# A change to a kernel

A Trainium2 kernel in raw Bass. Each change is traced through the code before it is run; then its result is given, and at the end why.

## The inputs

The reference program's inputs, by name, type and shape:

~~~text
x: float32 [128, 128, 128]
adj: float32 [128, 128, 128]
L0_gnn_epsilon: float32 []
L0_gnn_W1: float32 [128, 512]
L0_gnn_b1: float32 [512]
L0_gnn_rms_weight: float32 [512]
L0_gnn_W2: float32 [512, 128]
L0_gnn_b2: float32 [128]
L0_ffn_gate_w: float32 [128, 16]
L0_ffn_gate_b: float32 [16]
L0_ffn_w1: float32 [16, 128, 256]
L0_ffn_b1: float32 [16, 256]
L0_ffn_w2: float32 [16, 256, 128]
L0_ffn_b2: float32 [16, 128]
L0_ffn_gamma: float32 [128]
L0_ffn_beta: float32 [128]
~~~

## The kernel

This version passes the check below. Parts that the changes do not touch are left out, as marked.

~~~python
import concourse.bass as bass
from concourse import mybir
from contextlib import ExitStack
P = 128
NB = 128
GB = 4
NG = NB // GB
D = 128
H = 512
HC = H // P
E = 16
TOPK = 2
F = 256
FC = F // P
TOK = NB * P
ROW = D + 4
TILE = 256
TH = TILE // P
CAP = TOK + TILE
RING = 3
RING2 = 6
NT = TOK * TOPK // TILE + E - 1
CAP_T = CAP // TILE
FIRST = 8
CUTS = tuple(range(4, 26, 3))
FULL_AT = 29
NS = len(CUTS) + 2
MIX_FROM = 43
MIX_TURNS = 5
MIXED = RING * (3 + MIX_TURNS)
NQ = NS * E
WROW = F + FC * D + FC
SKIP = 1 << 20
LN_EPS = 1e-5
RMS_EPS = 1e-6
def gnn_moe(nc, x, adj_t, eps, w1, b1, rms_w, w2, b2, gate_w, gate_b, w_exp, b2_exp, gamma, beta, out):
    fp32, bf16, i32, u32 = mybir.dt.float32, mybir.dt.bfloat16, mybir.dt.int32, mybir.dt.uint32
    ALU, ACT, AX = mybir.AluOpType, mybir.ActivationFunctionType, mybir.AxisListType
    dispatched = nc.dram_tensor("dispatched", [(E + 1) * CAP, ROW], fp32, kind="Internal").ap()
    combined = nc.dram_tensor("combined", [TOK * TOPK, D], fp32, kind="Internal").ap()
    r_row = nc.dram_tensor("r_row", [RING, GB, P], fp32, kind="Internal").ap()
    b2_split = nc.dram_tensor("b2_split", [3, E * D], bf16, kind="Internal").ap()
    combined_by_node = combined.rearrange("(n b k) d -> n b k d", n=P, k=TOPK)
    ctx = ExitStack()
    with ctx:
        def sb(name, shape, dt=fp32):
            return ctx.enter_context(nc.sbuf_tensor(name, shape, dt))
        def sem(name):
            return ctx.enter_context(nc.semaphore(name))
        def ring_of(name, n):
            return [sem(f"{name}{k}") for k in range(n)]
        ident = sb("ident", [P, P])
        eps_ident = sb("eps_ident", [P, P])
        ones_f = sb("ones_f", [P, 1])
        ones_b = sb("ones_b", [P, P], bf16)
        before = sb("before", [P, P], bf16)
        iota_e = sb("iota_e", [P, E], i32)
        base_i = sb("base_i", [P, E], i32)
        base_e = sb("base_e", [P, E])
        iota_ti = sb("iota_ti", [P, 2], i32)
        iota_t = sb("iota_t", [P, 2])
        eps_sb = sb("eps_sb", [P, 1])
        w1_sb = sb("w1_sb", [P, H])
        w2_sb = sb("w2_sb", [P, HC, D])
        b1_sb = sb("b1_sb", [P, HC])
        rms_sb = sb("rms_sb", [P, HC])
        b2_sb = sb("b2_sb", [P, D])
        b2e_sb = sb("b2e_sb", [E, D])
        b2e_rest = sb("b2e_rest", [E, 2, D])
        b2e_part = sb("b2e_part", [E, 3, D], bf16)
        b2e = sb("b2e", [3, E * D], bf16)
        ln_eps = sb("ln_eps", [P, 1])
        ln_eps4 = sb("ln_eps4", [P, 1])
        rms_eps = sb("rms_eps", [P, 1])
        w1t_sb = sb("w1t_sb", [P, HC, D])
        gram = sb("gram", [P, D])
        cross = sb("cross", [P, 1])
        b1_sq = sb("b1_sq", [P, HC])
        b1_sum = sb("b1_sum", [P, 1])
        b1_norm = sb("b1_norm", [P, 1])
        gw_sb = sb("gw_sb", [P, E])
        gw2_sb = sb("gw2_sb", [P, E])
        gb_sb = sb("gb_sb", [P, E])
        gamma_sb = sb("gamma_sb", [P, D])
        beta_sb = sb("beta_sb", [P, D])
        xs = sb("xs", [P, NB, D])
        adj_sb = sb("adj_sb", [P, RING, GB, P])
        bn = sb("bn", [P, 2, RING, GB, 3])
        msv = sb("msv", [P, RING, GB])
        sd = sb("sd", [P, 3, RING, GB])
        rs = sb("rs", [P, 3, RING, GB])
        nb = sb("nb", [P, 2, RING, GB])
        xn = sb("xn", [P, RING, GB, D])
        agg = sb("agg", [P, RING, GB * P])
        work = sb("work", [P, RING, HC, GB * P])
# ... lines 96 to 121 left out
        iota_ef = sb("iota_ef", [P, E])
        f_m = sb("f_m", [1, 2, FIRST, E])
        f_s = sb("f_s", [1, 2, FIRST])
        f_r = sb("f_r", [1, FIRST])
        first_table = sb("first_table", [1, FIRST, 2], i32)
        room = work[:, :, :, :].rearrange("p a b c -> p (a b c)")
        t_m = sb("t_m", [P, 2, 2, NQ])
        t_s = sb("t_s", [P, 2, 2])
        t_r = sb("t_r", [P, 2])
        t_c = sb("t_c", [P, 2, 2])
        table = sb("table", [1, NT, 2], i32)
        pad_row = sb("pad_row", [1, E], i32)
        pad = sb("pad", [P, TH, ROW])
# ... lines 135 to 140 left out
        tout = sb("tout", [P, RING2, TH, D])
        moe = sb("moe", [P, RING, GB, TOPK, D])
        n3 = room[:, 0:RING * GB * D].rearrange("p (k j d) -> p k j d", k=RING, j=GB)
        g3 = xn
        o3 = agg[:].rearrange("p k (j d) -> p k j d", d=D)
        bank = [ctx.enter_context(nc.psum_tensor(f"bank{k}", [P, 512], fp32)) for k in range(8)]
        h_ps, agg_ps, out_ps, q_ps, misc_ps = bank[0:4], bank[4], bank[5], bank[6], bank[7]
# ... lines 148 to 203 left out
        slot_done = sem("slot_done")
        dest_done = sem("dest_done")
        scattered = ring_of("scattered", RING)
        tot_done = sem("tot_done")
        tab = sem("tab")
        cols_done = sem("cols_done")
        rows_done = sem("rows_done")
        table_done = sem("table_done")
        b2_cut = sem("b2_cut")
        b2_moved = sem("b2_moved")
        b2_in = sem("b2_in")
        hist_done = sem("hist_done")
        past_done = sem("past_done")
        cleared = sem("cleared")
        first_done = sem("first_done")
        pad_done = sem("pad_done")
        padded = sem("padded")
        tin_in = ring_of("tin_in", RING2)
        wts_in = ring_of("wts_in", RING2)
        t_tr = sem("t_tr")
        t_ut = sem("t_ut")
        t_h = sem("t_h")
        t_relu = sem("t_relu")
        t_gate = sem("t_gate")
        t_o = sem("t_o")
        beta_in = sem("beta_in")
        t_out = sem("t_out")
        t_scat = ring_of("t_scat", RING2)
        moe_in = ring_of("moe_in", RING)
        p_y = sem("p_y")
        p_sum = sem("p_sum")
        p_bn = sem("p_bn")
        p_sd = sem("p_sd")
        p_rs = sem("p_rs")
        p_nb = sem("p_nb")
        p_n = sem("p_n")
        p_g = sem("p_g")
        p_o = sem("p_o")
        stored = ring_of("stored", RING)
        def count(i, n, per=1, each=RING):
            return per * n if i is None else i * (per * each) + per * n
        def has(i, g, n=NG):
            return i is not None or 0 <= g < n
        def pipeline(eng, step, first, lead, turns, last, each=RING):
            for t in range(first, lead):
                step(None, t)
            with eng.Fori(0, turns) as i:
                for k in range(each):
                    step(i, lead + k)
            for t in range(lead + turns * each, last):
                step(None, t)
        P1 = (-7, 7, (NG - 7 - 7) // RING, NG + 3)
        P2 = (-1, 7, (NB - 2) // RING2, NT + 1)
        def summed_by_dve(i, g):
            return i is not None or g < MIXED
        def y_of(i, g, k):
            return moe[:, k, :, 0, :] if summed_by_dve(i, g) else y_ps[k].rearrange("p (j d) -> p j d", d=D)
        def tiles_and_groups(eng, tile_step, post_step, first):
            def mixed(i, t, g):
                for k in range(RING * GB):
                    tile_step(i, t + k, 2)
                    if k % GB == GB - 1:
                        post_step(i, g + k // GB)
            pipeline(eng, tile_step, first, 7, (MIX_FROM - 7) // RING2, MIX_FROM, RING2)
            span = RING * GB
            mixed(None, MIX_FROM, -2)
            mixed(None, MIX_FROM + span, RING - 2)
            with eng.Fori(0, MIX_TURNS) as i:
                mixed(i, MIX_FROM + 2 * span, 2 * RING - 2)
            mixed(None, MIX_FROM + (2 + MIX_TURNS) * span, (2 + MIX_TURNS) * RING - 2)
            for t in range(MIX_FROM + (3 + MIX_TURNS) * span, NT + 1):
                tile_step(None, t)
            for t in range(MIXED - 2, NG + 3):
                post_step(None, t)
        N_MADE = 6
        N_MADE2 = 16
        def pad_rows(r):
            return dispatched[bass.ds(r, TILE), :].rearrange("(p a) w -> p a w", a=TH)
        block = ctx.enter_context(nc.Block())
        @block.sync
        def _(sp):
            sp.dma_start(w1_sb[:], w1).then_inc(w1_in, 16)
            sp.dma_start(b1_sb[:], b1).then_inc(w1_in, 16)
            def step(i, t):
                g = t + 7
                if has(i, g):
                    k = g % RING
                    if g >= RING:
                        sp.wait_ge(bn_done[0], count(i, g - RING + 1))
                    b = count(i, g, GB)
                    sp.dma_start(xs[:, bass.ds(b, GB), :], x[:, bass.ds(b, GB), :]).then_inc(x_in[k], 16)
                g = t + 5
                if has(i, g):
                    k = g % RING
                    if g >= RING:
                        sp.wait_ge(agg_done, count(i, g - RING + 1))
                    sp.dma_start(adj_sb[:, k], adj_t[:, bass.ds(count(i, g, GB), GB), :]).then_inc(adj_in[k], 16)
                g = t + 1
                if has(i, g):
                    k = g % RING
                    sp.wait_ge(rb_out, count(i, g + 1))
                    sp.dma_start(r_row[k], rms_r[:, k, :]).then_inc(r_moved[k], 16)
                    sp.wait_ge(r_moved[k], count(i, g // RING + 1, 16, 1))
                    sp.dma_start(rms_b[:, k], r_row[k].rearrange("j n -> (j n)").partition_broadcast(P))\
                        .then_inc(rb_in[k], 16)
                if i is None and t == -5:
                    sp.dma_start(w2_sb[:], w2).then_inc(mid_in, 16)
            pipeline(sp, step, *P1)
            sp.wait_ge(b2_cut, 1)
            sp.dma_start(b2_split.rearrange("k (e d) -> e k d", d=D), b2e_part[:]).then_inc(b2_moved, 16)
            sp.wait_ge(b2_moved, 16)
            sp.dma_start(b2e[:], b2_split).then_inc(b2_in, 16)
            sp.wait_ge(made2, N_MADE2)
            sp.dma_start(pad_rows(E * CAP), pad[:]).then_inc(padded, 16)
            def tile_step(i, t, m=1, entries=table):
                n = t + 4
                if has(i, n, NT):
                    k = n % RING2
                    at = count(i, n, 1, RING2 * m)
                    _, (r, w) = nc.values_load_multi_w_load_instructions(
                        entries[0:1, bass.ds(at, 1), :].rearrange("p t q -> p (t q)"),
                        engines=[mybir.EngineType.SP], min_val=0, max_val=E * CAP)
                    w = nc.s_assert_within(w, 0, (E - 1) * P)
                    if n >= RING2:
                        sp.wait_ge(t_out, count(i, n - RING2 + 1, 1, RING2 * m))
                    sp.dma_start(tin[:, k], dispatched[bass.ds(r, TILE), :].rearrange("(a p) w -> p a w", p=P))\
                        .then_inc(tin_in[k], 16)
                    sp.dma_start(wts[:, k], w_exp[bass.ds(w, P), :]).then_inc(wts_in[k], 16)
            sp.wait_ge(first_done, 1)
            for k in range(RING):
                sp.wait_ge(scattered[k], 16 * GB * TOPK * len(range(k, FULL_AT, RING)))
            for n in range(RING2):
                tile_step(None, n - 4, entries=first_table)
            sp.wait_ge(pad_done, 1)
            _, starts = nc.values_load_multi_w_load_instructions(
                pad_row[0:1, 0:E // 2], engines=[mybir.EngineType.SP], min_val=0, max_val=E * CAP)
            for r in starts:
                sp.dma_start(pad_rows(r), pad[:]).then_inc(padded, 16)
            for n in range(RING2, FIRST):
                tile_step(None, n - 4, entries=first_table)
            sp.wait_ge(padded, 16 * (E + 1))
            sp.wait_ge(table_done, 1)
            for k in range(RING):
                sp.wait_ge(scattered[k], 16 * GB * TOPK * len(range(k, NG, RING)))
            def post_step(i, t):
                g = t + 2
                if has(i, g):
                    k = g % RING
                    if i is None and g - RING >= MIXED:
                        sp.wait_ge(p_y, g - RING - MIXED + 1)
                    elif g >= RING:
                        sp.wait_ge(p_n, count(i, g - RING + 1))
                    if i is None and g == MIXED:
                        for q in range(RING2):
                            sp.wait_ge(t_scat[q], 16 * TH * len(range(q, NT, RING2)))
                    elif g < MIXED:
                        tiles = GB * (g // RING * RING + CUTS[0]) + E - 1 + FIRST
                        sp.wait_ge(t_out, count(i, tiles + RING2, 1, RING * GB))
                    sp.dma_start(moe[:, k], combined_by_node[:, bass.ds(count(i, g, GB), GB)])\
                        .then_inc(moe_in[k], 16)
                g = t - 3
                if has(i, g):
                    k = g % RING
                    sp.wait_ge(p_o, count(i, g + 1))
                    sp.dma_start(out[:, bass.ds(count(i, g, GB), GB), :], o3[:, k]).then_inc(stored[k], 16)
            tiles_and_groups(sp, tile_step, post_step, FIRST - 4)
            for k in range(RING):
                sp.wait_ge(stored[k], 16 * len(range(k, NG, RING)))
        @block.gpsimd
        def _(pool):
            nc.gpsimd.memset(ident[:], 0.0).then_inc(ini, 1)
            nc.gpsimd.memset(ln_eps[:], LN_EPS).then_inc(made, 1)
            nc.gpsimd.memset(ln_eps4[:], 4 * LN_EPS).then_inc(made, 1)
            nc.gpsimd.memset(rms_eps[:], RMS_EPS).then_inc(made, 1)
            nc.gpsimd.memset(ones_f[:], 1.0).then_inc(made, 1)
            pool.wait_ge(ini, 1)
            nc.gpsimd.affine_select(out=ident[:], in_=ident[:], compare_op=ALU.not_equal, fill=1.0, base=0,
                                    pattern=[[-1, P]], channel_multiplier=1).then_inc(made, 1)
            nc.gpsimd.memset(ones_b[:], 1.0).then_inc(made, 1)
            nc.gpsimd.memset(before[:], 1.0).then_inc(ini2, 1)
            nc.gpsimd.memset(rows[:], 0.0).then_inc(ini2, 1)
            nc.gpsimd.memset(pad[:], 0.0).then_inc(ini2, 1)
            nc.gpsimd.memset(carry[:, 0], 0.0).then_inc(made2, 1)
            nc.gpsimd.iota(iota_e[:], pattern=[[1, E]], base=0, channel_multiplier=0).then_inc(made2, 1)
            nc.gpsimd.iota(base_i[:], pattern=[[CAP, E]], base=0, channel_multiplier=0).then_inc(made2, 1)
            nc.gpsimd.iota(iota_ti[:], pattern=[[P, 2]], base=0, channel_multiplier=1).then_inc(made2, 1)
            pool.wait_ge(ini2, 3)
            nc.gpsimd.affine_select(out=before[:], in_=before[:], compare_op=ALU.is_gt, fill=0.0, base=0,
                                    pattern=[[1, P]], channel_multiplier=-1).then_inc(made2, 1)
            for values, full, back in ((cap_t[:], CAP_T, (1 - E) * CAP_T), (jump[:, 1], 1, 1 - E)):
                nc.gpsimd.memset(values[:, :, 0:E - 1], float(full)).then_inc(made2, 1)
                nc.gpsimd.memset(values[:, 0:NS - 1, E - 1:E], float(back)).then_inc(made2, 1)
                nc.gpsimd.memset(values[:, NS - 1:NS, E - 1:E], float(full)).then_inc(made2, 1)
            for k in range(RING):
                nc.gpsimd.iota(rows[:, k, :, :, D:D + 1].bitcast(i32).rearrange("p b c o -> p (b c) o"),
                               pattern=[[1, GB * TOPK], [1, 1]], base=(k - RING) * GB * TOPK,
                               channel_multiplier=NB * TOPK).then_inc(made2, 1)
            nc.gpsimd.iota(pad[:, :, D:D + 1].bitcast(i32), pattern=[[0, TH], [0, 1]], base=SKIP,
                           channel_multiplier=0).then_inc(made2, 1)
            nc.gpsimd.memset(hot[:], 0.0).then_inc(made2, 1)
            pool.wait_ge(made2, N_MADE2)
            def step(i, t):
                g = t - 3
                if has(i, g):
                    k = g % RING
                    pool.wait_ge(slot_done, count(i, g + 1))
                    pool.wait_ge(dest_done, count(i, g + 1))
                    pool.wait_ge(tanh_done, count(i, g + 1))
                    pool.nop(nofuse=True)
                    for n in range(GB * TOPK):
                        nc.gpsimd.indirect_dma_start(
                            dispatched, bass.IndirectOffsetOnAxis(slot_i[:, k, n:n + 1], 0),
                            rows[:, k, n // TOPK, n % TOPK, :], None).then_inc(scattered[k], 16)
            pipeline(pool, step, *P1)
            def tile_step(i, t, m=1):
                n = t - 1
                if has(i, n, NT):
                    k = n % RING2
                    pool.wait_ge(t_out, count(i, n + 1, 1, RING2 * m))
                    pool.nop(nofuse=True)
                    for a in range(TH):
                        nc.gpsimd.indirect_dma_start(
                            combined, bass.IndirectOffsetOnAxis(tdest[:, k, a:a + 1], 0),
                            tout[:, k, a, :], None, bounds_check=TOK * TOPK - 1, oob_is_err=False)\
                            .then_inc(t_scat[k], 16)
            pipeline(pool, tile_step, *P2, RING2)
        @block.tensor
        def _(pe):
            pe.wait_ge(w1_in, 32)
            pe.wait_ge(made, N_MADE)
# ... lines 434 to 446 left out
            def step(i, t):
                def hidden(c):
                    if t >= 1:
                        pe.wait_ge(z_done, count(i, HC * (t - 1) + c + 1, 1, RING * HC))
                    nc.tensor.matmul(h_ps[c][:, :], w1_sb[:, c * P:(c + 1) * P], agg[:, t % RING],
                                     start=True, stop=True).then_inc(h_done, 1)
                def out_layer(g, graphs):
                    for j in graphs:
                        for c in range(HC):
                            last = nc.tensor.matmul(out_ps[:, j * D:(j + 1) * D],
                                                    work[:, g % RING, c, j * P:(j + 1) * P], w2_sb[:, c, :],
                                                    start=(c == 0), stop=(c == HC - 1))
                    return last
# ... lines 460 to 464 left out
                if has(i, g):
                    if i is None and g == 0:
                        pe.wait_ge(mid_in, 16 * 4)
                    pe.wait_ge(s_done, count(i, HC * (g + 1), 1, RING * HC))
# ... lines 469 to 472 left out
                if has(i, g):
                    k = g % RING
                    if i is None and g == 0:
                        pe.wait_ge(made2, N_MADE2)
                    pe.wait_ge(cnt_done, count(i, g + 1))
# ... lines 478 to 541 left out
                if has(i, g):
                    if i is None and g == 0:
                        pe.wait_ge(gw2_made, 1)
                    pe.wait_ge(ut_out, count(i, g + 1))
# ... lines 546 to 548 left out
                    last.then_inc(lg_done, 1)
                if i is None and t == NG - 1:
                    pe.wait_ge(hist_done, NS - 1)
                    pe.wait_ge(ms_out, NG)
                    for j in range(GB):
                        last = nc.tensor.matmul(q_ps[:, 0:(NS - 1) * E].rearrange("p (s e) -> p s e", e=E), ones_b[:],
                                                hist[:, :, j, :], start=(j == 0), stop=(j == GB - 1))
                    last.then_inc(past_done, 1)
            pipeline(pe, step, *P1)
            pe.wait_ge(carry_done, NG)
            pe.wait_ge(slote_done, NG)
            pe.wait_ge(ms_out, NG)
            for j in range(GB):
                last = nc.tensor.matmul(misc_ps[:, 0:E], ones_b[:], carry[:, NG % RING, j, :],
                                        start=(j == 0), stop=(j == GB - 1))
            last.then_inc(tot_done, 1)
# ... lines 565 to 570 left out
            def tile_step(i, t, m=1):
                n = t - 1
                if has(i, n, NT):
                    e = pe.value_load(table[0:1, bass.ds(count(i, n, 1, RING2 * m), 1), 1], min_val=0,
                                      max_val=(E - 1) * D)
                n = t + 1
                if has(i, n, NT):
                    k = n % RING2
                    pe.wait_ge(tin_in[k], count(i, n // RING2 + 1, 16, m))
                    if n >= 1:
                        pe.wait_ge(t_ut, count(i, n, 1, RING2 * m))
                    for a in range(TH):
                        last = nc.tensor.transpose(tut_ps[:, a * P:(a + 1) * P], tin[:, k, a, 0:D],
                                                   ident[:])
                    last.then_inc(t_tr, 1)
                n = t
                if has(i, n, NT):
                    k = n % RING2
                    pe.wait_ge(wts_in[k], count(i, n // RING2 + 1, 16, m))
                    pe.wait_ge(t_ut, count(i, n + 1, 1, RING2 * m))
                    if n >= 2:
                        pe.wait_ge(t_relu, count(i, n - 1, 1, RING2 * m))
                    for c in range(FC):
                        last = nc.tensor.matmul(hid_ps[n % 2][:, c * TILE:(c + 1) * TILE],
                                                wts[:, k, c * P:(c + 1) * P], tut[:, n % 2, :],
                                                start=True, stop=True)
                    last.then_inc(t_h, 1)
                n = t - 1
                if has(i, n, NT):
                    k = n % RING2
                    pe.wait_ge(t_relu, count(i, n + 1, 1, RING2 * m))
                    if n >= 2:
                        pe.wait_ge(t_out, count(i, n - 1, 1, RING2 * m))
                    nc.tensor.matmul(exp_ps[n % 2][:, 0:TH * D].rearrange("p (a d) -> p a d", d=D), ones_b[0:3, :],
                                     b2e[0:3, bass.ds(e, D)].unsqueeze(1).broadcast_to([3, TH, D]),
                                     start=True, stop=False)
                    for a in range(TH):
                        for c in range(FC):
                            last = nc.tensor.matmul(exp_ps[n % 2][:, a * D:(a + 1) * D],
                                                    hid[:, n % 2, c, a * P:(a + 1) * P],
                                                    wts[:, k, F + c * D:F + (c + 1) * D],
                                                    start=False, stop=(a == TH - 1 and c == FC - 1))
                    last.then_inc(t_o, 1)
            pe.wait_ge(x1_done, NG)
            pe.wait_ge(table_done, 1)
            pe.wait_ge(b2_in, 16)
            def post_step(i, t):
                g = t
                if i is None and MIXED <= g < NG:
                    k = g % RING
                    pe.wait_ge(moe_in[k], count(i, g // RING + 1, 16, 1))
                    if g - RING >= MIXED:
                        pe.wait_ge(p_n, g - RING + 1)
                    nc.tensor.matmul(y_ps[k][:, :], ident[:], moe[:, k, :, 0, :], start=True, stop=False)
                    nc.tensor.matmul(y_ps[k][:, :], ident[:], moe[:, k, :, 1, :], start=False, stop=True)\
                        .then_inc(p_y, 1)
            tiles_and_groups(pe, tile_step, post_step, -1)
        @block.scalar
        def _(act):
# ... lines 630 to 639 left out
            def step(i, t):
# ... lines 641 to 662 left out
                if has(i, g):
                    k = g % RING
                    if i is None and g == 0:
                        act.wait_ge(made2, N_MADE2)
                    if g >= RING:
# ... lines 668 to 670 left out
                    for j in range(GB):
                        last = nc.scalar.activation(
                            rows[:, k, j, :, 0:D],
                            xs[:, bass.ds(count(i, g, GB) + j, 1), :].broadcast_to([P, TOPK, D]),
                            ACT.Identity, bias=nb[:, 1, k, j:j + 1], scale=rs[:, 1, k, j:j + 1])
                    last.then_inc(u_done, 1)
# ... lines 677 to 681 left out
                if has(i, g):
                    k = g % RING
                    act.wait_ge(nb_done[0], count(i, g + 1))
                    if g >= RING:
                        act.wait_ge(agg_done, count(i, g - RING + 1))
                    act.nop(nofuse=True)
                    for j in range(GB):
                        last = nc.scalar.activation(
                            xn[:, k, j, :],
                            xs[:, bass.ds(count(i, g, GB) + j, 1), :].rearrange("p o d -> p (o d)"),
                            ACT.Identity, bias=nb[:, 0, k, j:j + 1], scale=rs[:, 0, k, j:j + 1])
                    last.then_inc(xn_done, 1)
                g = t - 2
                if has(i, g):
                    act.wait_ge(ut_done, count(i, g + 1))
                    nc.scalar.activation(ut[:], misc_ps[:, :], ACT.Copy).then_inc(ut_out, 1)
                def half_gap(g):
                    act.wait_ge(gap_done, count(i, g + 1))
                    gap = rows[:, g % RING, :, :, D + 1:D + 2].rearrange("p j c o -> p (j c o)")
                    nc.scalar.activation(gap, gap, ACT.Tanh, scale=0.5).then_inc(tanh_done, 1)
                if not has(i, t) and has(i, t - 3):
                    half_gap(t - 3)
                g = t
                if has(i, g):
                    for c in range(HC):
                        act.wait_ge(z_done, count(i, HC * g + c + 1, 1, RING * HC))
                        z = work[:, g % RING, c, :]
                        nc.scalar.activation(z, z, ACT.Silu, scale=rms_sb[:, c:c + 1]).then_inc(s_done, 1)
                        if c == 0 and has(i, t - 3):
                            half_gap(t - 3)
            pipeline(act, step, *P1)
            act.wait_ge(pad_done, 1)
            _, starts = nc.values_load_multi_w_load_instructions(
                pad_row[0:1, E // 2:E], engines=[mybir.EngineType.Activation], min_val=0, max_val=E * CAP)
            for r in starts:
                act.dma_start(pad_rows(r), pad[:]).then_inc(padded, 16)
            def tile_step(i, t, m=1):
                n = t
                if has(i, n, NT):
                    k = n % RING2
                    if n >= 2:
                        act.wait_ge(t_o, count(i, n - 1, 1, RING2 * m))
                    act.wait_ge(t_h, count(i, n + 1, 1, RING2 * m))
                    for c in range(FC):
                        last = nc.scalar.activation(
                            hid[:, n % 2, c, :], hid_ps[n % 2][:, c * TILE:(c + 1) * TILE], ACT.Relu,
                            bias=wts[:, k, F + FC * D + c:F + FC * D + c + 1], scale=2.0)
                    last.then_inc(t_relu, 1)
            def post_step(i, t):
                g = t - 1
                if has(i, g):
                    k = g % RING
                    if g >= RING:
                        act.wait_ge(p_g, count(i, g - RING + 1))
                    act.wait_ge(p_nb, count(i, g + 1))
                    act.nop(nofuse=True)
                    for j in range(GB):
                        last = nc.scalar.activation(n3[:, k, j, :], y_of(i, g, k)[:, j, :], ACT.Identity,
                                                    bias=nb[:, 0, k, j:j + 1], scale=rs[:, 0, k, j:j + 1])
                    last.then_inc(p_n, 1)
                g = t
                if has(i, g):
                    k = g % RING
                    act.wait_ge(p_bn, count(i, g + 1))
                    nc.scalar.activation(sd[:, 0, k, :], bn[:, 0, k, :, 2], ACT.Sqrt, bias=ln_eps[:, 0:1],
                                         scale=1.0 / D)\
                        .then_inc(p_sd, 1)
            tiles_and_groups(act, tile_step, post_step, -1)
        @block.vector
        def _(dve):
            n = [0]
            def link(ins):
                n[0] += 1
                ins.then_inc(tab, 1)
                dve.wait_ge(tab, n[0])
            def setup_gram():
                dve.wait_ge(w1_in, 32)
                nc.vector.tensor_tensor(b1_sq[:], b1_sb[:], b1_sb[:], ALU.mult).then_inc(gram_ev, 1)
                dve.wait_ge(gram_ev, 1)
                nc.vector.tensor_reduce(b1_sum[:], b1_sq[:], axis=AX.X, op=ALU.add).then_inc(gram_ev, 1)
                dve.wait_ge(gram_tr, 1)
                nc.vector.tensor_copy(w1t_sb[:].rearrange("p c d -> p (c d)"), h_ps[0][:, :]).then_inc(gram_ev, 1)
                dve.wait_ge(eps_in, 32)
                nc.vector.tensor_scalar(eps_ident[:], ident[:], eps_sb[:, 0:1], None, ALU.mult)\
                    .then_inc(eps_made, 1)
                dve.wait_ge(gram_mm, 1)
                nc.vector.tensor_copy(gram[:], h_ps[1][:, 0:D]).then_inc(gram_out, 1)
                nc.vector.tensor_scalar(cross[:], h_ps[2][:, 0:1], 2.0, None, ALU.mult).then_inc(gram_out, 1)
                nc.vector.tensor_copy(b1_norm[:], h_ps[3][:, 0:1]).then_inc(gram_out, 1)
                dve.wait_ge(eps_made, 1)
                dve.wait_ge(gram_out, 3)
            def setup_out():
                dve.wait_ge(mid_in, 16 * 4)
                nc.vector.tensor_scalar(gw2_sb[:], gw_sb[:], 2.0, None, ALU.mult).then_inc(gw2_made, 1)
            def setup_tiles():
                dve.wait_ge(made2, N_MADE2)
                dve.wait_ge(late_in, 16 * 3)
                link(nc.vector.tensor_copy(base_e[:], base_i[:]))
                link(nc.vector.tensor_copy(iota_t[:], iota_ti[:]))
                link(nc.vector.tensor_copy(iota_ef[:], iota_e[:]))
                link(nc.vector.tensor_copy(b2e_part[:, 0], b2e_sb[:]))
                link(nc.vector.tensor_tensor(b2e_rest[:, 0], b2e_sb[:], b2e_part[:, 0], ALU.subtract))
                link(nc.vector.tensor_copy(b2e_part[:, 1], b2e_rest[:, 0]))
                link(nc.vector.tensor_tensor(b2e_rest[:, 1], b2e_rest[:, 0], b2e_part[:, 1], ALU.subtract))
                nc.vector.tensor_copy(b2e_part[:, 2], b2e_rest[:, 1]).then_inc(b2_cut, 1)
            def tiles_of(totals, s, n, more):
                link(nc.vector.tensor_scalar(nt_i[:, 0, s:s + n, :], totals, float(more), None, ALU.add))
                link(nc.vector.tensor_single_scalar(nt_i[:, 1, s:s + n, :], nt_i[:, 0, s:s + n, :],
                                                    TILE.bit_length() - 1, op=ALU.arith_shift_right))
            def running_sum(s, n):
                for step in range(4):
                    a, b = run[:, step % 2, s:s + n, :], run[:, (step + 1) % 2, s:s + n, :]
                    link(nc.vector.tensor_tensor(b[:, :, E // 2:], a[:, :, E // 2:],
                                                 a[:, :, E // 2 - (1 << step):E // 2 + E - (1 << step)], ALU.add))
            flat = lambda a: a.rearrange("p s e -> p (s e)")
            def segments(s, n):
                link(nc.vector.tensor_tensor(run[:, 0, s:s + n, E // 2:], upto_t[:, s + 1:s + 1 + n, :],
                                             upto_t[:, s:s + n, :], ALU.subtract))
                running_sum(s, n)
                link(nc.vector.tensor_tensor(end_t[:, s:s + n, :], run[:, 0, s:s + n, E // 2:],
                                             sum_t[:, s:s + n].unsqueeze(2).broadcast_to([P, n, E]), ALU.add))
                link(nc.vector.tensor_tensor(flat(jump[:, 0, s:s + n]), flat(upto_t[:])[:, s * E + 1:(s + n) * E + 1],
                                             flat(upto_t[:])[:, (s + 1) * E:(s + n + 1) * E], ALU.subtract))
                link(nc.vector.tensor_tensor(jump[:, 0, s:s + n], jump[:, 0, s:s + n], cap_t[:, s:s + n], ALU.add))
            def first_tiles():
                dve.wait_ge(past_done, 1)
                past = q_ps[:, 0:(NS - 1) * E].rearrange("p (s e) -> p s e", e=E)
                tiles_of(past[:, 0:NS - 2], 0, NS - 2, TILE - 1)
                tiles_of(past[:, NS - 2:NS - 1], NS - 2, 1, 0)
                link(nc.vector.tensor_copy(nt_f[:], nt_i[:, 1, 0:NS - 1, :]))
                full = nt_f[:, NS - 2, :]
                link(nc.vector.tensor_copy(run[:, 0, NS - 1, E // 2:], full))
                running_sum(NS - 1, 1)
                link(nc.vector.scalar_tensor_tensor(out=fill[:], in0=full, scalar=float(FIRST),
                                                    in1=run[:, 0, NS - 1, E // 2:], op0=ALU.add, op1=ALU.subtract))
                link(nc.vector.scalar_tensor_tensor(out=upto_t[:, 1, :], in0=fill[:], scalar=0.0, in1=full,
# ... lines 818 to 821 left out
                segments(0, NS - 1)
                across = lambda a: a.unsqueeze(1).broadcast_to([1, FIRST, E])
                link(nc.vector.tensor_tensor(f_m[:, 0], across(end_t[0:1, 0, :]),
                                             iota_ef[0:1, 0:FIRST].unsqueeze(2).broadcast_to([1, FIRST, E]),
                                             ALU.is_le))
                link(nc.vector.tensor_tensor(f_m[:, 1], f_m[:, 0], across(jump[0:1, 0, 0, :]), ALU.mult))
                link(nc.vector.tensor_reduce(f_s[:], f_m[:], axis=AX.X, op=ALU.add))
                link(nc.vector.tensor_tensor(f_r[:], f_s[:, 1, :], iota_ef[0:1, 0:FIRST], ALU.add))
                link(nc.vector.tensor_scalar(first_table[:, :, 0], f_r[:], float(TILE), None, ALU.mult))
                nc.vector.tensor_scalar(first_table[:, :, 1], f_s[:, 0, :], float(P), None, ALU.mult)\
                    .then_inc(first_done, 1)
            def pair_statistics(ln, k, q, rows_of_two):
                return nc.vector.bn_stats(bn[:, ln, k, 2 * q:2 * q + 2, :].rearrange("p j s -> p (j s)"),
                                          rows_of_two.rearrange("p j d -> p d j"))
            def statistics(ln, i, g):
                for q in range(GB // 2):
                    last = pair_statistics(ln, g % RING, q, xs[:, bass.ds(count(i, g, GB) + 2 * q, 2), :])
                last.then_inc(bn_done[ln], 1)
            def scales(kind, i, g):
                k = g % RING
                dve.wait_ge(sd_done[kind], count(i, g + 1))
                nc.vector.reciprocal(rs[:, kind, k], sd[:, kind, k]).then_inc(rs_done[kind], 1)
            def offset(ln, i, g):
                k = g % RING
                dve.wait_ge(rs_done[ln], count(i, g + 1))
                nc.vector.scalar_tensor_tensor(out=nb[:, ln, k], in0=bn[:, ln, k, :, 1], scalar=-1.0,
                                               in1=rs[:, ln, k], op0=ALU.mult, op1=ALU.mult)\
                    .then_inc(nb_done[ln], 1)
            def step(i, t):
                if i is None and t == -4:
                    setup_gram()
                if i is None and t == -1:
                    setup_out()
                if i is None and t == 1:
                    setup_tiles()
                if i is None and t == 2:
                    nc.vector.memset(run[:], 0.0).then_inc(cleared, 1)
                    nc.vector.memset(upto_t[:, 0, :], 0.0).then_inc(cleared, 1)
# ... lines 860 to 910 left out
                if has(i, g):
# ... lines 912 to 927 left out
                    nc.vector.tensor_copy(slot_i[:, k, :], slot_f[:]).then_inc(slot_done, 1)
                    if (g + 1 in CUTS or g + 1 == FULL_AT) if i is None else g % RING == 0:
                        cut = NS - 2 if i is None and g + 1 == FULL_AT else count(i, (g - RING) // RING, 1, 1)
                        dve.wait_ge(carry_done, count(i, g + 1))
                        nc.vector.tensor_copy(hist[:, bass.ds(cut, 1)].rearrange("p s j e -> p (s j e)"),
                                              carry[:, (k + 1) % RING].rearrange("p j e -> p (j e)"))\
                            .then_inc(hist_done, 1)
# ... lines 935 to 950 left out
                if has(i, g):
                    xb = xs[:, bass.ds(count(i, g, GB), GB), :]
                    dve.wait_ge(xn_done, count(i, g + 1))
                    nc.vector.tensor_tensor(xb, xb, b2_sb[:, :].unsqueeze(1).broadcast_to([P, GB, D]), ALU.add)\
# ... lines 955 to 961 left out
                if has(i, g):
                    x1 = xs[:, bass.ds(count(i, g, GB), GB), :]
                    dve.wait_ge(xb_done, count(i, g + 1))
                    dve.wait_ge(out_done, count(i, g + 1))
# ... lines 966 to 971 left out
                if has(i, g):
                    dve.wait_ge(ms_done, count(i, g + 1))
                    nc.vector.tensor_scalar(msv[:, g % RING], q_ps[:, 0:GB], b1_norm[:, 0:1], 0.0,
                                            ALU.add, ALU.max).then_inc(ms_out, 1)
                if i is None and t == NG:
                    first_tiles()
            pipeline(dve, step, *P1)
# ... lines 979 to 994 left out
            dve.wait_ge(rows_done, 1)
            nc.vector.tensor_copy(table[:].rearrange("p t q -> p q t"), q_ps[0:1, :].rearrange("p (q t) -> p q t", q=2)[:, :, 0:NT])\
                .then_inc(table_done, 1)
            dve.wait_ge(u_done, NG)
            def tile_step(i, t, m=1):
                n = t + 1
                if has(i, n, NT):
                    dve.wait_ge(t_tr, count(i, n + 1, 1, RING2 * m))
                    if n >= 2:
                        dve.wait_ge(t_h, count(i, n - 1, 1, RING2 * m))
                    nc.vector.tensor_copy(tut[:, n % 2, :], tut_ps[:, 0:TILE]).then_inc(t_ut, 1)
                n = t - 1
                if has(i, n, NT):
                    k = n % RING2
                    nc.vector.tensor_scalar(gate[:, n % 2], tin[:, k, :, D + 1], 0.5, 0.5, ALU.mult, ALU.add)\
                        .then_inc(t_gate, 1)
                b = t - 7
                if has(i, b, NB):
                    row = xs[:, bass.ds(count(i, b, 1, RING2 * m), 1), :].rearrange("p o d -> p (o d)")
                    nc.vector.tensor_tensor(row, row, beta_sb[:], ALU.add).then_inc(beta_in, 1)
                if has(i, n, NT):
                    if n >= RING2:
                        dve.wait_ge(t_scat[k], count(i, n // RING2, 16 * TH, m))
                    nc.vector.tensor_copy(tdest[:, k], tin[:, k, :, D:D + 1].bitcast(i32)
                                          .rearrange("p a o -> p (a o)"))
                    dve.wait_ge(t_o, count(i, n + 1, 1, RING2 * m))
                    dve.wait_ge(t_gate, count(i, n + 1, 1, RING2 * m))
                    for a in range(TH):
                        last = nc.vector.scalar_tensor_tensor(
                            out=tout[:, k, a, :], in0=exp_ps[n % 2][:, a * D:(a + 1) * D],
                            scalar=gate[:, n % 2, a:a + 1], in1=tin[:, k, a, 0:D], op0=ALU.mult, op1=ALU.add)
                    last.then_inc(t_out, 1)
            def post_step(i, t):
                g = t - 1
                if has(i, g):
                    k = g % RING
                    dve.wait_ge(p_sd, count(i, g + 1))
                    nc.vector.reciprocal(rs[:, 0, k], sd[:, 0, k, :]).then_inc(p_rs, 1)
                g = t - 1
                if has(i, g):
                    k = g % RING
                    dve.wait_ge(p_rs, count(i, g + 1))
                    nc.vector.scalar_tensor_tensor(out=nb[:, 0, k], in0=bn[:, 0, k, :, 1], scalar=-1.0,
                                                   in1=rs[:, 0, k], op0=ALU.mult, op1=ALU.mult)\
                        .then_inc(p_nb, 1)
                g = t
                if has(i, g):
                    k = g % RING
                    if summed_by_dve(i, g):
                        dve.wait_ge(moe_in[k], count(i, g // RING + 1, 16, 1))
                        nc.vector.tensor_tensor(moe[:, k, :, 0, :], moe[:, k, :, 0, :], moe[:, k, :, 1, :],
                                                ALU.add).then_inc(p_sum, 1)
                        dve.wait_ge(p_sum, count(i, g + 1))
                    else:
                        dve.wait_ge(p_y, g - MIXED + 1)
                    dve.nop(nofuse=True)
                    for q in range(GB // 2):
                        last = pair_statistics(0, k, q, y_of(i, g, k)[:, 2 * q:2 * (q + 1), :])
                    last.then_inc(p_bn, 1)
                g = t - 2
                if has(i, g):
                    k = g % RING
                    dve.wait_ge(p_n, count(i, g + 1))
                    nc.vector.tensor_tensor(g3[:, k], n3[:, k],
                                            gamma_sb[:, :].unsqueeze(1).broadcast_to([P, GB, D]), ALU.mult)\
                        .then_inc(p_g, 1)
                g = t - 2
                if has(i, g):
                    k = g % RING
                    if g >= RING:
                        dve.wait_ge(stored[k], count(i, g // RING, 16, 1))
                    dve.wait_ge(p_g, count(i, g + 1))
                    dve.wait_ge(beta_in, count(i, g + 1, GB))
                    nc.vector.tensor_tensor(o3[:, k], g3[:, k], xs[:, bass.ds(count(i, g, GB), GB), :], ALU.add)\
                        .then_inc(p_o, 1)
            tiles_and_groups(dve, tile_step, post_step, -1)
def kernel(**inputs):
# ... lines 1072 to 1092 left out
    args = [nc.dram_tensor(f"in_{k}", v.shape, mybir.dt.from_np(v.dtype), kind="ExternalInput").ap()
            for k, v in arrays.items()]
    out = nc.dram_tensor("out_0", (P, NB, D), mybir.dt.float32, kind="ExternalOutput").ap()
# ... lines 1096 to 1099 left out
~~~

## The check

Each version is built for the chip and then run in the instruction-level simulator with its race detector on. The run must end, and the outputs must be finite and agree with the reference within bounds. A version can fail by a data race, a semaphore race, a deadlock, NaN or inf, wrong values, a read of memory that it has not written, or a refusal by the build. The simulator fills memory that was never written with NaN and refuses most reads of bytes that still belong to an earlier tile.

## Change 1, to the kernel above

~~~diff
--- before.py
+++ after.py
@@ -346,26 +346,25 @@
             for k in range(RING):
                 sp.wait_ge(scattered[k], 16 * GB * TOPK * len(range(k, NG, RING)))
             def post_step(i, t):
+                if i is None:
+                    rest_of_groups(t)
+            def rest_of_groups(t):
                 g = t + 2
-                if has(i, g):
-                    k = g % RING
-                    if i is None and g - RING >= MIXED:
+                if MIXED <= g < NG:
+                    k = g % RING
+                    if g - RING >= MIXED:
                         sp.wait_ge(p_y, g - RING - MIXED + 1)
-                    elif g >= RING:
-                        sp.wait_ge(p_n, count(i, g - RING + 1))
-                    if i is None and g == MIXED:
+                    else:
+                        sp.wait_ge(p_n, g - RING + 1)
+                    if g == MIXED:
                         for q in range(RING2):
                             sp.wait_ge(t_scat[q], 16 * TH * len(range(q, NT, RING2)))
-                    elif g < MIXED:
-                        tiles = GB * (g // RING * RING + CUTS[0]) + E - 1 + FIRST
-                        sp.wait_ge(t_out, count(i, tiles + RING2, 1, RING * GB))
-                    sp.dma_start(moe[:, k], combined_by_node[:, bass.ds(count(i, g, GB), GB)])\
-                        .then_inc(moe_in[k], 16)
+                    sp.dma_start(moe[:, k], combined_by_node[:, bass.ds(g * GB, GB)]).then_inc(moe_in[k], 16)
                 g = t - 3
-                if has(i, g):
-                    k = g % RING
-                    sp.wait_ge(p_o, count(i, g + 1))
-                    sp.dma_start(out[:, bass.ds(count(i, g, GB), GB), :], o3[:, k]).then_inc(stored[k], 16)
+                if MIXED <= g < NG:
+                    k = g % RING
+                    sp.wait_ge(p_o, g + 1)
+                    sp.dma_start(out[:, bass.ds(g * GB, GB), :], o3[:, k]).then_inc(stored[k], 16)
             tiles_and_groups(sp, tile_step, post_step, FIRST - 4)
             for k in range(RING):
                 sp.wait_ge(stored[k], 16 * len(range(k, NG, RING)))
@@ -746,6 +745,20 @@
                     nc.scalar.activation(sd[:, 0, k, :], bn[:, 0, k, :, 2], ACT.Sqrt, bias=ln_eps[:, 0:1],
                                          scale=1.0 / D)\
                         .then_inc(p_sd, 1)
+                g = t + 2
+                if summed_by_dve(i, g):
+                    k = g % RING
+                    if g >= RING:
+                        act.wait_ge(p_n, count(i, g - RING + 1))
+                    tiles = GB * (g // RING * RING + CUTS[0]) + E - 1 + FIRST
+                    act.wait_ge(t_out, count(i, tiles + RING2, 1, RING * GB))
+                    act.dma_start(moe[:, k], combined_by_node[:, bass.ds(count(i, g, GB), GB)])\
+                        .then_inc(moe_in[k], 16)
+                g = t - 3
+                if i is not None or 0 <= g < MIXED:
+                    k = g % RING
+                    act.wait_ge(p_o, count(i, g + 1))
+                    act.dma_start(out[:, bass.ds(count(i, g, GB), GB), :], o3[:, k]).then_inc(stored[k], 16)
             tiles_and_groups(act, tile_step, post_step, -1)
         @block.vector
         def _(dve):
~~~

### Trace

1. The hunks, in order.
   - SP `post_step`: does nothing when `i` is set; otherwise it calls `rest_of_groups(t)`. This loads `moe[:, k]` and stores `o3[:, k]` only for `MIXED <= g < NG`, using `p_y`, `p_n`, `t_scat`, `p_o`, `moe_in` and `stored`.
   - ACT `post_step`: gains the load for `g = t + 2` when `summed_by_dve(i, g)`, with waits on `p_n` and `t_out` and an increment of `moe_in[k]`. It also gains the store for `g = t - 3` below `MIXED`, with a wait on `p_o` and an increment of `stored[k]`.
   - No buffer, bank or semaphore is added.

2. Constants. `MIXED` = 3·(3+5) = 24, `NG` = 32, `NT` = 128+15 = 143, `span` = 12.
   `tiles_and_groups` calls `post_step` with these t: None -2, -1, 0 after tile steps 46, 50, 54; None 1, 2, 3 after 58, 62, 66; looped 4, 5, 6 plus 3i for five turns (4 to 18); None 19, 20, 21 after 130, 134, 138; tile steps 139 to 143; then None 22 to 34.

3. Coverage of loads. On ACT, t = -2..3 gives g = 0..5, the loop gives 6..20, and t = 19..21 gives 21..23. At t = 22, g = 24 and `summed_by_dve` is false.
   On SP, t = 22..29 gives 24..31, and earlier t give g at most 23. Each group is loaded once. No negative g reaches the ACT test, because t is at least -2.

4. Coverage of stores. On ACT, t = 3 gives 0, the loop gives 1..15, 19..21 give 16..18 and 22..26 give 19..23. On SP, t = 27..34 gives 24..31. Each group is stored once.
   The looped offsets agree: `count(i, g, GB)` is 12i + 4g, so turn 0 with t = 4 loads blocks 24..27 (g = 6), and turn 4 with t = 6 loads blocks 48+32 = 80..83 (g = 20).

5. Can the load overwrite `moe` while group g-3 is still read? ACT waits `count(i, g - RING + 1)` on `p_n`. At t = 1, g = 3 and the value is 1; group 0's `last.then_inc(p_n, 1)` is issued by the same step's first block.
   At t = 4 + 3i the value is 4 + 3i, just issued for group 3 + 3i. A wait on the engine's own completion semaphore stands between, so ACT's queue order is not what is relied on.
   The DVE sum and `pair_statistics` on that slot precede `p_bn`, then `p_sd`, `p_nb` and `p_n`. All readers are finished.

6. Is the scattered data in `combined` before the ACT load reads it? For g = 0..2, `tiles` = 4·4+15+8 = 39 and the wait is `t_out` >= 45.
   Tile 44's `t_out` comes after DVE waited `t_scat[2]` >= 32·7, which completes tile 38. Tiles 39..43 waited likewise for 33..37, and earlier tiles cover the rest. So 39 tiles have landed.
   The Trainium skill's DMA page says only the full increment shows that data landed, and these are full counts of 32 per tile. For g = 3..5 it is 57, looped 69 + 12i, and for 21..23 it is 129. The count is the one formerly used by SP, and the argument runs through DVE, so the waiting engine does not alter it. That 39 tiles contain those nodes depends on `first_tiles`, partly left out; the change leaves it alone.

7. Does ACT block on `t_out` while tiles need ACT? At t = -2 ACT has issued relu through tile 46 and needs `t_out` 45, made in DVE tile step 45.
   That step needs `t_tr` 47, `t_h` 45 and `t_o` 45; PE's expert matmul for tile 44 needs `t_relu` 45. ACT has issued 47, so it can proceed.
   At t = 1 ACT has relu through 58 and needs tile 56: DVE step 57, after its own post t = 0 only. At t = 4 + 3i relu reaches 70 + 12i and tile 68 + 12i is needed. At t = 19 relu reaches 130 and tile 128 is needed. At the second and third post of each block the threshold does not rise.
   SP has no post wait in this stretch, so its tile loads run on against `t_out` alone. Pool waits only `t_out`.

8. Can ACT and DVE wait on each other over groups? ACT at t waits `p_nb` t (DVE step t, needing `p_sd` from ACT t-1), then `p_bn` t+1 (DVE step t, needing group t loaded by ACT at t-2). The store waits `p_o` t-2, made in DVE step t-1.
   That DVE step needs `p_sd` for t-2, `moe_in` for t-1 (ACT t-3), `p_n` for t-3 (ACT t-2) and `stored` for group t-6 (ACT t-3).
   Every requirement points to an earlier ACT step. At t = 3: `p_o` 1 comes from DVE step 2, needing group 2 loaded at ACT t = 0. At t = 26: `p_o` 24 comes from DVE step 25, which needs group 25.
   Group 25 is summed by PE after SP's `rest_of_groups(23)`, which waits `p_n` 23 from ACT t = 23. It closes.

9. The tail on SP. `rest_of_groups(22)` waits `p_n` 22 from ACT t = 22, then every `t_scat`, which Pool reaches independently since all tile steps precede post 22 on PE, ACT and DVE.
   `rest_of_groups(24)` waits `p_n` 24, issued at ACT t = 24 before its `p_bn` 25 wait. `rest_of_groups(25)` loads 27 and waits `p_y` 1, made by PE from group 24. `rest_of_groups(27)` stores 24 and waits `p_o` 25, from DVE step 26, which needs `stored[0]` 128, i.e. ACT's store of 21 at t = 24. No cycle appears.

10. `moe_in` and `stored` are now raised from two queues. Could increments from SP meet a wait meant for ACT's? `moe_in[0]` reaches 128 with group 21 on ACT; SP's group 24 starts only after `p_n` 22, which follows DVE's wait for 128. PE then waits 144. Slots 1 and 2 follow with `p_n` 23 and 24.
    `stored[0]` reaches 128 with group 21; DVE waits 128 before writing `o3` for 24, and SP's store waits `p_o` 25. Only one DMA is in flight per semaphore, which is the skill's rule against partial counts from two transfers. SP's final waits of 176, 176 and 160 cover both queues' stores.

11. Is each store ordered with `o3`? ACT waits `p_o` for g+1, raised by the DVE add into `o3[:, k]`; DVE rewrites that slot only after `stored[k]` 16·(g//3). The load destination has the DVE wait on `moe_in[k]` before the sum. Both hold across queues.

12. Legality. ACT is an HWDGE issuer by the DMA page, and both transfers are fp32 copies between DRAM and SBUF without cast. Per partition the source of a load is 4·2·128·4 = 4096 contiguous bytes, far from the descriptor limit. Dynamic starts use `i`, from ACT's own `Fori`. `rest_of_groups` is defined before any call runs.

13. Weighing: no fault remains. The riskiest new access is ACT's load of `combined` into `moe[:, k]`, closed by `act.wait_ge(t_out, count(i, tiles + RING2, 1, RING * GB))` together with the `p_n` wait. The handover of semaphores at group 24 is closed by `sp.wait_ge(p_n, g - RING + 1)` and `sp.wait_ge(p_o, g + 1)`. The forecast is a pass.

Verdict before the run: it passes the check (chance of passing: 92 in 100).

### Result

The version failed with a data race.

~~~text
RaceCondition: Single-core race (core 0)
WRITE(agg) without proper synchronization with prior op READ(agg) that updates stored2 to 16, but this WRITE only waited on stored2 >= 0. The prior op is SDMA packets on HWDGE queue of Activation (qActDynamicHW) engines 0,1,2,3,4,5,6,7,8,9,10,11,12,13,14,15 (#26 on engine 0).
Prior Instruction I-8156 : ACT DMACopy out=[dt.float32@out_0_set:R[Activation_tmp_8154][[16384, 128], [1, 512]], R64[Activation_bcreg1_lo:Activation_bcreg1_hi]] in=[dt.float32@agg_set+1024:[[1536, 128], [1, 512]], R64[Activation_bcreg1_lo:Activation_bcreg1_hi]] queue=qActDynamicHW mode=Copy oob_is_err=True cce_op=AluOpType.bypass single_packet=False ant_dge_precooked=True  update:S[stored2]+=16
Current Instruction I-10550 : DVE TensorTensor out=[dt.float32@agg_set+1024:[[1536, 128], [1, 512]]] in=[dt.float32@xn_set+1024:[[1536, 128], [1, 512]], dt.float32@xs_set:R[DVE_tmp_10557][[16384, 128], [1, 512]]] op=AluOpType.add  update:S[p_o]++1
~~~

## Trying a fix

The message says that the DVE add into `o3` (`agg_set+1024`, slot 2) has no effective wait on `stored2`, while ACT's store that raises it to 16 (group 2) may still read the slot. DVE's `g = t - 2` in the first looped post step, t = 4, is 2 + 3i. The guard `if g >= RING:` tests only the 2, so no turn emits the wait, though turn 1 overwrites group 2 with group 5. Step 11 assumed that wait. Formerly SP's later tile loads likely covered this: they followed the store in its rings, and DVE waited for their data through PE. Moving the store with `act.dma_start(out[...], o3[:, k])` removed that cover. A repair can emit the wait in looped steps. The other printed `g >= RING` guards of the mixed loop start at 3 or more.

~~~diff
--- before.py
+++ after.py
@@ -1075,5 +1075,5 @@
                 if has(i, g):
                     k = g % RING
-                    if g >= RING:
+                    if i is not None or g >= RING:
                         dve.wait_ge(stored[k], count(i, g // RING, 16, 1))
                     dve.wait_ge(p_g, count(i, g + 1))
~~~

For the looped slot 2 the count becomes 16i: 0 at group 2, 16 at group 5, up to 64 at group 14, exactly the stores that must have finished. At t = 7 DVE needs the store ACT issues at t = 5, which needs only `p_o` 3 from DVE step 4, so no cycle forms. New is a register wait for 0 in turn 0, harmless in meaning. A further ordering once supplied by SP's rings could still surface, which is the main risk. Chance of passing: 88 in 100.

The patched version passed the check.

The run confirms that the wait now emitted for looped slot 2 removes the race, and that a count of 0 in turn 0 is accepted. It does not show what ordered the slot before; that was inferred. The patched version was not run on a chip. It cures the fault and keeps both transfers on ACT. The forecast's "needs only `p_o` 3" is false: ACT's queue must first pass `p_bn` 6, from DVE step 5, which still precedes step 7.

## Why change 1 failed

`if g >= RING:` is decided while the code is built, from the base index and not from `i`. By the Trainium skill's DMA page, when a later descriptor of one queue on one engine completes, an earlier one has finished reading.

On SP, tile 79's load followed group 2's store; both span 128 partitions, so all 16 engines. DVE had passed `t_tr` for tile 83 before t = 7.

On a chip nothing in the failing version orders the store's read against the overwrite, so `out` could be corrupted; not run.

The trace in hindsight. Step 11 went wrong: "DVE rewrites that slot only after `stored[k]` 16·(g//3)". It took the wait as present for every group and did not evaluate `if g >= RING:` with the looped t. Step 2 had already listed the loop's first t as 4, so `g = t - 2` = 2 was one subtraction away. Groups 17, 20 and 23 do wait in slot 2; groups 5, 8, 11 and 14 do not.

Step 8 repeats the assumption by listing "`stored` for group t-6" as a requirement of the DVE step. Step 10's "Only one DMA is in flight per semaphore" also leans on it for `stored[2]` between groups 2 and 14.

No step asked what else had ordered the store while it was on SP's queue. The tile loads that followed it there, and DVE's later `t_tr` waits, would have shown what the move gave up.

To carry over. When a DMA moves to another issuing queue, evaluate each build-time `if` around the waits on its semaphore at the loop's first index, and check whether a later DMA on the old queue was ordering the buffer's reuse.
